# Graph layer: edge attention, linear attention and a mixture of experts

A Trainium2 kernel in raw Bass, and a series of changes to it. Each change is traced through the code, then its result is given.

The kernel runs in phases: edge lists, weight preparation, node projection, attention over edges, and experts. In `attend`, 55 steps each take `SV` = 8 list rows of `CH` = 4 chunks of 128 edges; Pool gathers table rows into `xg[q]`, double-buffered by the parity of the step. ScalarE packs scores, takes exponentials and does part of the weighting, TensorE transposes, looks up and sums through one-hot matrices, and VectorE builds those matrices, keeps the running maximum and adds into `K.acc`. Each compute producer has a count, started at `ONE` by `start_counts`, and consumers wait for `ONE` plus the number of increments they need. `y_d` and `ya_d` start 16 further ahead, which lets Pool gather for two steps before any products exist.

## The inputs

The reference program's inputs, by name, type and shape:

~~~text
x: float32 [6250, 256]
src: int32 [200000]
dst: int32 [200000]
L0_gnn_W: float32 [256, 256]
L0_gnn_att_src: float32 [4, 64]
L0_gnn_att_dst: float32 [4, 64]
L0_mix_W_qkv: float32 [256, 768]
L0_mix_b_qkv: float32 [768]
L0_mix_W_out: float32 [256, 256]
L0_mix_b_out: float32 [256]
L0_ffn_Wr: float32 [256, 8]
L0_ffn_br: float32 [8]
L0_ffn_W1: float32 [8, 256, 256]
L0_ffn_b1: float32 [8, 256]
L0_ffn_g1: float32 [8, 256]
L0_ffn_be1: float32 [8, 256]
L0_ffn_m1: float32 [8, 256]
L0_ffn_v1: float32 [8, 256]
L0_ffn_W2: float32 [8, 256, 256]
L0_ffn_b2: float32 [8, 256]
L0_ffn_g2: float32 [8, 256]
L0_ffn_be2: float32 [8, 256]
L0_ffn_m2: float32 [8, 256]
L0_ffn_v2: float32 [8, 256]
L0_ffn_Wo: float32 [8, 256, 256]
L0_ffn_bo: float32 [8, 256]
~~~

## The kernel

This version passes the check below. Parts that the changes do not touch are left out, as marked.

~~~python
from contextlib import ExitStack
import numpy as np
import concourse.bass as bass
from concourse import mybir
ALU = mybir.AluOpType
ACT = mybir.ActivationFunctionType
AX = mybir.AxisListType.X
F32 = mybir.dt.float32
BF16 = mybir.dt.bfloat16
I32 = mybir.dt.int32
P = 128
N, D = 6250, 256
HEADS, HD = 4, 64
NB = -(-N // P)
NPAD = NB * P
EDGES = 200000
CH = 4
GE = CH * P
NG = -(-EDGES // GE)
NX = NB - 1
SV = 8
NS = -(-(NG + NX) // SV)
NVT = 448
TT = NVT * CH // P
LROWS = NVT + 1
NODST = 7000
BIG = 1.0e34
HC = HD + 1
RW = HEADS * HC
TW = RW + HEADS
MW = 2 * D + 2
E, LN_EPS, BN_EPS, DIV_EPS, NORM_EPS = 8, 1e-5, 1e-3, 1e-7, 1e-12
IB = 7
NI = NB // IB
IN_ = IB * P
HN = IN_ // 2
SLOPE = 0.2
ONE = 1
C_ID, C_IOTA, C_VALID, C_GLAST, C_THR, C_W = 0, P, 2 * P, 2 * P + NB, 2 * P + NB + 1, 2 * P + NB + 2
def bc(ap, axis, n):
    a = ap.unsqueeze(axis)
    shape = list(a.shape)
    shape[axis] = n
    return a.to_broadcast(shape)
def chain(eng, sem):
    n = [0]
    def link(ins):
        n[0] += 1
        ins.then_inc(sem, 1)
        eng.wait_ge(sem, ONE + n[0])
    return link
def settle(eng, sem):
    eng.sem_inc(sem, 1)
class Mem:
    sems = []
    def __init__(self, nc, ctx):
        self.nc, self.ctx, self.counts = nc, ctx, []
    def sb(self, name, shape, dt=F32):
        return self.ctx.enter_context(self.nc.sbuf_tensor(name, shape, dt))
    def ps(self, name, shape, dt=F32):
        return self.ctx.enter_context(self.nc.psum_tensor(name, shape, dt))
    def sem(self, name):
        Mem.sems.append(self.nc.alloc_semaphore(name=name))
        return Mem.sems[-1]
    def count(self, name):
        self.counts.append(self.sem(name))
        return self.counts[-1]
    def start_counts(self, ahead=()):
        with self.nc.Block() as block:
            @block.gpsimd
            def _(pool):
                for c in self.counts:
                    pool.sem_inc(c, ONE)
                for c, n in ahead:
                    pool.sem_inc(c, n)
# ... lines 76 to 97 left out
def edge_lists(nc, io, dr, K, W):
    with ExitStack() as ctx:
# ... lines 100 to 127 left out
        with nc.Block() as block:
            @block.sync
            def _(sp):
                sp.dma_start(K.cst[:], io["cst"]).then_inc(consts_in, 16)
                sp.dma_start(row[:], io["cst_row"]).then_inc(consts_in, 16)
                sp.dma_start(first_i[:], io["firsts"]).then_inc(first_in, 16)
                for name in ("src", "dst"):
                    sp.dma_start(dr[name][0:NG, :], io[name][0:NG, :]).then_inc(copied, 16)
                    sp.dma_start(dr[name][NG + NX:LROWS, :], io[name][NG + NX:LROWS, :]).then_inc(copied, 16)
                sp.wait_ge(gathered, 32)
                for k, name in enumerate(("src", "dst")):
                    sp.dma_start(dr[name][NG:NG + NX, :], xrows[1:1 + NX, k, :]).then_inc(extra_in, 16)
                sp.wait_ge(copied, 64)
                sp.wait_ge(extra_in, 32)
                flat = {k: dr[k].rearrange("g e -> (g e)") for k in ("src", "dst")}
                for k, (name, ahead) in enumerate((("dst", 0), ("dst", 1), ("src", 0))):
                    sp.dma_start(raw[:, k, :, :], flat[name][ahead:ahead + TT * P * P]
                                 .rearrange("(t p e) -> p t e", p=P, e=P)).then_inc(tile_in, 16)
            @block.scalar
            def _(act):
                for dst, src in W.loads:
                    act.dma_start(dst, src).then_inc(W.loaded, 16)
            @block.gpsimd
            def _(pool):
                pool.wait_ge(idx_ready, ONE + 1)
                for k, name in enumerate(("src", "dst")):
                    pool.indirect_dma_start(xrows[:, k, :], None, io[name],
                                            bass.IndirectOffsetOnAxis(ap=gidx[:, 0:1], axis=0)).then_inc(gathered, 16)
            @block.tensor
            def _(pe):
                pe.wait_ge(ones_set, ONE + 1)
                pe.wait_ge(firsts_f, ONE + 1)
                pe.matmul(ps_row[:, 0:NG], ones[0:1, :], base[0:1, 0:NG], start=True, stop=True).then_inc(first_bc, 1)
                pe.wait_ge(idx_ready, ONE + 1)
                pe.transpose(ps_pen[0:1, 0:P], cnt[:, 2:3], K.cst[:, C_ID:C_ID + P]).then_inc(pen_t, 1)
                pe.wait_ge(rows_ready, ONE + 1)
                pe.matmul(ps_base[:, 0:NVT], ones[0:1, :], base[0:1, :], start=True, stop=True).then_inc(rows_bc, 1)
                pe.matmul(ps_brk[:, 0:NVT], ones[0:1, :], brk[0:1, :], start=True, stop=True).then_inc(rows_bc, 1)
                with pe.Fori(0, TT // 2) as i:
                    for q in range(2):
                        pe.wait_ge(cast, ONE + i * 8 + (4 * q + 4))
                        pe.wait_ge(spread, ONE + i * 6 + 3 * q)
                        for k in range(3):
                            pe.transpose(ps_t[q][:, k * P:(k + 1) * P], rawf[q][:, k, :],
                                         K.cst[:, C_ID:C_ID + P]).then_inc(turned, 1)
            @block.vector
            def _(dve):
# ... lines 175 to 217 left out
                def spreads(q, i):
                    dve.wait_ge(turned, ONE + i * 6 + (3 * q + 3))
                    at = bass.ds(i * (2 * P) + q * P, P)
                    dve.tensor_tensor(K.rel[:, at].rearrange("p (v j) -> p v j", j=CH),
                                      ps_t[q][:, 0:P].rearrange("p (v j) -> p v j", j=CH),
                                      bc(base_bc[:, bass.ds(i * (2 * P // CH) + q * (P // CH), P // CH)], 2, CH),
                                      ALU.subtract).then_inc(spread, 1)
                    dve.tensor_copy(K.ix[:, at], ps_t[q][:, P:2 * P]).then_inc(spread, 1)
                    dve.tensor_copy(K.last[:, at], ps_t[q][:, 2 * P:3 * P]).then_inc(spread, 1)
                casts(0, 0, 0)
                with dve.Fori(0, TT // 2 - 1) as i:
# ... lines 229 to 234 left out
def weights(nc, K, W):
    with ExitStack() as ctx:
# ... lines 237 to 248 left out
        with nc.Block() as block:
            @block.scalar
            def _(act):
                act.wait_ge(var_ready, ONE + 1)
                act.activation(std[:], bnp[:, 8:10, :], ACT.Sqrt).then_inc(std_ready, 1)
            @block.tensor
            def _(pe):
                pe.wait_ge(w_in, len(W.loads) * 16)
                for ch in range(2):
                    for kh in range(2):
                        pe.transpose(ps[ch][:, kh * P:(kh + 1) * P],
                                     wqkv[:, kh, 2 * D + ch * P:2 * D + (ch + 1) * P],
                                     K.cst[:, C_ID:C_ID + P]).then_inc(turned, 1)
                pe.wait_ge(wvt_ready, ONE + 2)
                for mh in range(2):
                    for ch in range(2):
                        pe.matmul(ps[2][:, mh * D:(mh + 1) * D], wvt[:, ch, mh, :], wout[:, ch, :],
                                  start=(ch == 0), stop=(ch == 1)).then_inc(wvo, 1)
                pe.wait_ge(bvr_ready, ONE + 1)
                for ch in range(2):
                    pe.matmul(ps[3][:, 0:D], bvr[:, ch, :], wout[:, ch, :],
                              start=(ch == 0), stop=(ch == 1)).then_inc(bvw, 1)
                pe.wait_ge(bq_ready, ONE + 1)
                for kh in range(2):
                    pe.transpose(ps[4][:, kh * P:(kh + 1) * P], K.bq[:, kh * P:(kh + 1) * P],
                                 K.cst[:, C_ID:C_ID + P]).then_inc(bq_turned, 1)
            @block.vector
            def _(dve):
# ... lines 277 to 294 left out
                dve.engine_nop().then_inc(bq_ready, 1)
                dve.tensor_copy(bvr[:], bc(bvc[:], 2, P)).then_inc(bvr_ready, 1)
                link(dve.tensor_scalar(bnp[:, 8:10, :], bnp[:, 8:10, :], BN_EPS, None, ALU.add))
                dve.engine_nop().then_inc(var_ready, 1)
# ... lines 299 to 305 left out
                for ch in range(2):
                    dve.tensor_copy(wvt[:, ch, :, :], ps[ch][:, 0:D].rearrange("p (a b) -> p a b", b=P)).then_inc(wvt_ready, 1)
                dve.wait_ge(wvo, ONE + 4)
                link(dve.tensor_copy(K.wvo[:], ps[2][:].rearrange("p (a b) -> p a b", b=D)))
# ... lines 310 to 314 left out
def project(nc, io, dr, K):
    with ExitStack() as ctx:
# ... lines 317 to 348 left out
            def zero(c):
                return 0
# ... lines 351 to 358 left out
        with nc.Block() as block:
            @block.sync
            def _(sp):
                def load(q, at):
                    sp.dma_start(x7[q][:], io["x"][bass.ds(at, IN_), :].rearrange("(j p) c -> p j c", p=P)).then_inc(x_in[q], 16)
# ... lines 364 to 389 left out
            @block.gpsimd
            def _(pool):
                pool.memset(k_acc[:], 0.0).then_inc(added, 1)
                pool.memset(kk_acc[:], 0.0).then_inc(added, 1)
                def back(q, t, u, ahead):
                    pool.wait_ge(kn_d, ONE + t(IB) + IB)
                    pool.wait_ge(added, ONE + t(2) + 2)
                    pool.tensor_tensor(k_acc[:], k_acc[:], k7[:], ALU.add).then_inc(added, 1)
                    pool.wait_ge(kk_d, ONE + t(IB) + IB)
                    pool.tensor_tensor(kk_acc[:], kk_acc[:], kk7[:], ALU.add).then_inc(added, 1)
                pipeline(pool, lambda q, t, u: None, back)
            @block.tensor
# ... lines 402 to 445 left out
            def _(act):
                def front(q, t, u):
                    act.wait_ge(var_d, ONE + t(1) + 1)
                    act.activation(var[:, 1, :], var[:, 0, :], ACT.Sqrt).then_inc(std_d, 1)
                def back(q, t, u, ahead):
                    for j in range(IB):
                        act.wait_ge(kb_d, ONE + t(IB) + (j + 1))
                        act.activation(k7[:, j, :], k7[:, j, :], ACT.Square, accum_out=ks7[:, 0, j:j + 1]).then_inc(k2_d, 1)
                        if j == 0:
                            act.wait_ge(rows_stored[q], u(16) + 16)
                            act.wait_ge(init_d, ONE + t(2))
                        act.wait_ge(proj_d, ONE + t(IB) + (j + 1))
                        act.copy(rows7[q][:, j, 0:RW].rearrange("p (h c) -> p h c", c=HC)[:, :, 0:HD],
                                 ps_p[j % 2][:, 0:D].rearrange("p (h c) -> p h c", c=HD))
                        act.copy(rows7[q][:, j, RW:RW + 2 * HEADS], ps_p[j % 2][:, D:D + 2 * HEADS]).then_inc(rows_d, 1)
                    act.wait_ge(rows_d, ONE + t(IB) + IB)
                    act.dma_start(dr["table"][bass.ds(t(IN_), IN_), :].rearrange("(j p) c -> p j c", p=P),
                                  rows7[q][:, :, 0:TW]).then_inc(rows_stored[q], 16)
                    act.wait_ge(added, ONE + t(2) + 2)
                    for j in range(IB):
                        act.wait_ge(kn_d, ONE + t(IB) + (j + 1))
                        act.activation(kk7[:, j, :], k7[:, j, :], ACT.Square).then_inc(kk_d, 1)
                        if j == 0 and ahead:
                            front(*ahead)
                pipeline(act, front, back)
                act.wait_ge(fin, ONE + 2)
                act.activation(ssb[:, 4:6], ssb[:, 2:4], ACT.Sqrt).then_inc(end_sq, 1)
            @block.vector
            def _(dve):
# ... lines 475 to 496 left out
                def turn(q, t, u):
                    dve.wait_ge(xnt_stored[q], u(16) + 16)
                    for j in range(IB):
                        dve.wait_ge(turned, ONE + t(IB) + (j + 1))
                        dve.tensor_copy(xnt7[q][:, j, :, :].rearrange("p k n -> p (k n)"), ps_t[j % 2][:, 0:2 * P]).then_inc(xnt_d, 1)
                def front(q, t, u):
                    for j in range(IB):
# ... lines 504 to 507 left out
                def back(q, t, u, ahead):
# ... lines 509 to 522 left out
                    dve.wait_ge(r2_d, ONE + t(1) + 1)
                    dve.tensor_tensor(ks7[:, 1, :], ks7[:, 2, :], K.cst[:, bass.ds(t(IB) + C_VALID, IB)], ALU.mult).then_inc(r3_d, 1)
                    dve.wait_ge(r3_d, ONE + t(1) + 1)
                    for j in range(IB):
# ... lines 527 to 541 left out
                dve.wait_ge(sums_d, ONE + NI * IB)
                dve.tensor_copy(att[:], ps_a[:].rearrange("p (a b) -> p a b", b=D)).then_inc(fin, 1)
                dve.wait_ge(col_mm, ONE + 4)
                dve.tensor_copy(ssb[:, 0:4], ps_s[:, 0:4]).then_inc(fin, 1)
                link(dve.memset(K.kvw[:, :, D:D + 1], 1.0))
                dve.wait_ge(end_sq, ONE + 1)
                link(dve.tensor_scalar(ssb[:, 6:8], ssb[:, 4:6], NORM_EPS, float(N) ** 0.5, ALU.max, ALU.mult))
                link(dve.reciprocal(ssb[:, 6:8], ssb[:, 6:8]))
                dve.wait_ge(end_mm, ONE + 4)
                for mh in range(2):
                    link(dve.scalar_tensor_tensor(K.kvw[:, mh, 0:D], K.bvw[:], ssb[:, mh:mh + 1], ps_p[mh][:, 0:D],
                                                  ALU.mult, ALU.add))
                    link(dve.tensor_scalar(K.kvw[:, mh, 0:D], K.kvw[:, mh, 0:D], ssb[:, 6 + mh:7 + mh], None, ALU.mult))
def attend(nc, dr, K):
    with ExitStack() as ctx:
        m = Mem(nc, ctx)
        xg = [m.sb(f"xg{q}", [P, SV, CH, TW]) for q in range(2)]
        idx = [m.sb(f"idx{q}", [P, SV * CH], I32) for q in range(2)]
        spacer = m.sb("spacer", [P, P])
        hot = [m.sb(f"hot{q}", [P, SV, CH, P], BF16) for q in range(2)]
        hotw = [m.sb(f"hotw{q}", [P, CH, P]) for q in range(2)]
        hot_t = m.sb("hot_t", [P, SV, CH * P], BF16)
        y = [m.sb(f"y{q}", [P, CH, RW]) for q in range(2)]
        dlist = [m.sb(f"dlist{q}", [HEADS * SV, GE], I32) for q in range(2)]
        dbig = m.sb("dbig", [HEADS * SV, GE])
        step_ = m.sb("seg_step", [HEADS * SV, GE])
        asrc = m.sb("asrc", [P, CH, HEADS, SV])
        fmax = m.sb("fmax", [HEADS * SV, GE])
        tails = m.sb("tails", [P, 2, SV, CH, HEADS])
        tail = m.sb("tail", [P, SV, CH, 3 * HEADS + 1], BF16)
        pair_rest = m.sb("pair_rest", [P, 2, HEADS * SV])
        pair = m.sb("pair", [P, 3, 2 * HEADS, SV], BF16)
        st = m.sb("st", [P, 4 + 3 * HEADS * SV])
        sv_ = m.sb("sv", [P, HEADS * SV])
        gone = m.sb("gone", [P, SV])
        zz = m.sb("zz", [P, 4, HEADS * SV])
        fo = m.sb("fo", [P, HEADS * SV])
        sc = m.sb("sc", [P, SV * CH * HEADS])
        w = m.sb("w", [P, SV * CH, HEADS])
        ps_t, ps_fm, ps_l, ps_q = (m.ps(n, [P, 512]) for n in ("ps_at", "ps_fm", "ps_l", "ps_q"))
        NM = 3 * HEADS + 1
        ps_f, ps_m = ps_fm[:, 0:CH * HEADS * SV], ps_fm[:, CH * HEADS * SV:CH * HEADS * SV + SV * NM]
        xb = m.sb("xb", [P, 2, P])
        q2t, q4t = m.sb("q2t", [P, 2, P]), m.sb("q4t", [P, 2, P])
        mixed = m.sb("mixed", [P, MW])
        xb_in, mix_out = m.sem("xb_in"), m.sem("mix_out")
        ps_o = [m.ps(f"ps_o{i}", [P, 2 * CH * P], BF16) for i in range(2)]
        ps_y = [m.ps(f"ps_y{i}", [P, 512]) for i in range(2)]
        got = [[m.sem(f"gathered{q}_{v}") for v in range(SV)] for q in range(2)]
        settled = m.count("settled_a")
        spaced = m.count("spaced")
        dl_in = [m.sem(f"dlist_in{q}") for q in range(2)]
        (idx_d, hot_d, dbig_d, step_d, at_d, fmax_d, ft_d, tail_d, sm_d, loaded, gone_d, sv_d, mx_d, run_d,
         saved, old1, old_d, z_d, lk_d, fa_d, fo_d, ho_d, ht_d, look_d, s1_d, s2_d, s3_d, s4_d, w_d,
         vo_d, qt_d, q2_d, q4_d, mix_d, mixc_d, hotw_d, ya_d, msum_d, tp1_d, tp2_d, tp3_d, pp_d, z1_d, lk1_d,
         y_d, py_d, sc_d, acc_d, as_d) = map(m.count, (
            "idx_staged", "hot_built", "dst_scaled", "segments_done", "asrc_turned", "fmax_done", "fmax_turned",
            "tails_done", "max_summed", "state_loaded", "gone_done", "sv_done", "max_with_state", "running_max",
            "state_saved", "old_shifted", "old_done", "fold_z", "fold_leaky", "fold_arg", "fold_done", "hot_turned",
            "hot_t_done", "looked_up", "score_z", "score_leaky", "score_less", "score_capped",
            "weights_done", "values_copied", "q_turned", "q_squared", "q_fourth", "mix_products", "mix_copied", "hot_widened", "y_done_act", "max_joined", "tail_first", "tail_second", "tail_third",
            "pair_parts", "max_shifted", "max_leaky", "y_done", "y_summed", "acc_scaled", "acc_done", "asrc_packed"))
        YV = CH - 1
        SN, S0, S1, S2 = 1, 1, 1 + HEADS * SV, 1 + 2 * HEADS * SV
        def hv(t, at):
            return t[:, at:at + HEADS * SV].rearrange("p (h v) -> p h v", v=SV)
        def steps(eng, body):
            with eng.Fori(0, NS // 2) as i:
                for q in range(2):
                    body(q, i, lambda k, q=q, i=i: i * (2 * k) + q * k)
            if NS % 2:
                body(0, NS // 2, lambda k: (NS - 1) * k)
        m.start_counts(((mix_out, 16), (y_d, 2 * SV), (ya_d, 2 * SV), (dbig_d, 1)))
        with nc.Block() as block:
            @block.gpsimd
            def _(pool):
                def body(q, i, n):
                    pool.wait_ge(idx_d, ONE + n(1) + 1)
                    for v in range(SV):
                        pool.wait_ge(y_d, ONE + n(SV) + (v + 1))
                        pool.wait_ge(ya_d, ONE + n(SV) + (v + 1))
                        settle(pool, settled)
                        for j in range(CH):
                            c = v * CH + j
                            pool.indirect_dma_start(
                                xg[q][:, v, j, :], None, dr["table"],
                                bass.IndirectOffsetOnAxis(ap=idx[q][:, c:c + 1], axis=0)).then_inc(got[q][v], 16)
                            pool.wait_ge(spaced, ONE + n(SV * CH) + c)
                            settle(pool, settled)
                            pool.memset(spacer[:], 0.0).then_inc(spaced, 1)
                steps(pool, body)
            @block.sync
            def _(sp):
                def body(q, i, n):
                    sp.wait_ge(qt_d, ONE + n(1))
                    settle(sp, settled)
                    sp.dma_start(xb[:].rearrange("p k n -> p (k n)"),
                                 dr["xnt"][bass.ds(n(1), 1)].rearrange("o p c -> (o p) c")).then_inc(xb_in, 16)
                    sp.wait_ge(dbig_d, ONE + n(1))
                    for h in range(HEADS):
                        sp.dma_start(dlist[q][h * SV:(h + 1) * SV, :],
                                     dr["dst"][bass.ds(n(SV), SV), :]).then_inc(dl_in[q], 16)
                    sp.wait_ge(mixc_d, ONE + n(1) + 1)
                    settle(sp, settled)
                    sp.dma_start(dr["mix"][bass.ds(n(P), P), :], mixed[:]).then_inc(mix_out, 16)
                steps(sp, body)
                sp.wait_ge(mix_out, 16 + 16 * NS)
            @block.scalar
            def _(act):
                def body(q, i, n):
# ... lines 652 to 656 left out
                    act.wait_ge(at_d, ONE + n(CH))
                    act.copy(asrc[:], xg[q][:, :, :, RW:TW].rearrange("p v j h -> p j h v")).then_inc(as_d, 1)
                    act.wait_ge(look_d, ONE + n(1))
                    for p in range(SV // 2):
# ... lines 661 to 669 left out
                    act.activation(q4t[:], q2t[:], ACT.Square).then_inc(q4_d, 1)
                    act.copy(mixed[:, D + 2:MW], ps_q[:, D:2 * D]).then_inc(vo_d, 1)
                    for v in range(2):
                        widen(v, q, n)
                    act.wait_ge(mix_d, ONE + n(1) + 1)
                    act.copy(mixed[:, 0:D + 2], ps_q[:, 0:D + 2]).then_inc(mixc_d, 1)
                    act.wait_ge(fa_d, ONE + n(1) + 1)
                    act.wait_ge(acc_d, ONE + n(SV))
                    act.activation(fo[:], zz[:, 3, :], ACT.Exp).then_inc(fo_d, 1)
                    act.wait_ge(s4_d, ONE + n(1) + 1)
                    act.activation(w[:], sc[:].rearrange("p (c h) -> p c h", h=HEADS), ACT.Exp).then_inc(w_d, 1)
                    for v in range(SV):
                        if v >= 2:
                            widen(v, q, n)
                        act.wait_ge(w_d, ONE + n(1) + 1)
                        act.wait_ge(py_d, ONE + n(SV) + max(v - 1, 0))
                        for h in range(HEADS):
                            at = slice(h * HC, (h + 1) * HC)
# ... lines 688 to 690 left out
                def widen(v, q, n):
                    act.wait_ge(hot_d, ONE + n(4) + 4)
                    act.wait_ge(py_d, ONE + n(SV) + max(v - 1, 0))
                    act.copy(hotw[v % 2][:], hot[q][:, v, :, :]).then_inc(hotw_d, 1)
                steps(act, body)
            @block.tensor
            def _(pe):
                ident = K.cst[:, C_ID:C_ID + P]
                def body(q, i, n):
                    pe.wait_ge(fmax_d, ONE + n(1))
                    pe.wait_ge(as_d, ONE + n(1) + 1)
                    for j in range(CH):
                        pe.transpose(ps_t[0:HEADS * SV, j * P:(j + 1) * P],
                                     asrc[:, j, :, :].rearrange("p h v -> p (h v)"), ident).then_inc(at_d, 1)
                    pe.wait_ge(hot_d, ONE + n(4) + 4)
                    for v in range(SV):
                        p = v // 2
# ... lines 708 to 745 left out
                    for v in range(SV):
                        for j in range(CH):
                            c = v * CH + j
                            for k in range(3):
                                mm = pe.matmul(ps_l[:, c * 8:c * 8 + 8], hot_t[:, v, j * P:(j + 1) * P], pair[:, k, :, v],
                                               start=(k == 0), stop=(k == 2))
                    mm.then_inc(look_d, 1)
                    for v in range(SV):
                        pe.wait_ge(hotw_d, ONE + n(SV) + (v + 1))
                        pe.wait_ge(y_d, ONE + n(SV) + (2 * SV + v + 1))
                        pe.wait_ge(acc_d, ONE + n(SV) + max(v - 1, 0))
                        for j in range(CH):
                            if j == YV:
                                pe.wait_ge(ya_d, ONE + n(SV) + (2 * SV + v + 1))
                            mm = pe.matmul(ps_y[v % 2][:, 0:RW], hotw[v % 2][:, j, :], y[v % 2][:, j, :],
                                           start=(j == 0), stop=(j == CH - 1))
                        mm.then_inc(py_d, 1)
                steps(pe, body)
            @block.vector
            def _(dve):
                dve.memset(st[:], 0.0).then_inc(gone_d, 1)
                dve.wait_ge(gone_d, ONE + 1)
                flat = HEADS * SV
                def build(part, q, at):
                    k = SV // 4
                    rel = K.rel[:, bass.ds(at + part * (k * CH), k * CH)]
                    dve.tensor_tensor(hot[q][:, part * k:(part + 1) * k, :, :].rearrange("p v j n -> p (v j) n"),
                                      bc(K.cstb[:, P:2 * P], 1, k * CH), bc(rel, 2, P), ALU.is_equal).then_inc(hot_d, 1)
                for q in range(2):
                    dve.tensor_copy(idx[q][:], K.ix[:, q * SV * CH:(q + 1) * SV * CH]).then_inc(idx_d, 1)
                for part in range(4):
                    build(part, 0, 0)
                def body(q, i, n):
                    nxt = 1 - q, n(SV * CH) + SV * CH
                    dve.wait_ge(dbig_d, ONE + n(1) + 2)
                    dve.memset(step_[:, 0:1], 0.0).then_inc(step_d, 1)
                    dve.tensor_tensor(step_[:, 1:GE], dbig[:, 0:GE - 1], dbig[:, 1:GE], ALU.subtract).then_inc(step_d, 1)
                    dve.wait_ge(step_d, ONE + n(2) + 2)
                    dve.wait_ge(at_d, ONE + n(CH) + CH)
                    dve.tensor_tensor_scan(fmax[:], step_[:], ps_t[0:flat, :], -BIG, ALU.add, ALU.max).then_inc(fmax_d, 1)
                    words = [dve.value_load(K.blk[0:1, bass.ds(n(2) + k, 1)], min_val=0, max_val=(1 << 24) - 1)
                             for k in range(2)]
                    blk = [nc.s_assert_within(dve.snap((words[v // 4] >> (6 * (v % 4))) & 63), 0, NB - 1, skip_runtime_bounds_check_because="destinations are nodes")
                           for v in range(SV)]
                    last = K.last[:, bass.ds(n(SV * CH), SV * CH)].rearrange("p (v j) -> p v j", j=CH)
                    dve.wait_ge(ft_d, ONE + n(CH) + CH)
                    dve.wait_ge(sm_d, ONE + n(1))
                    kept = ps_f[:, 0:CH * flat].rearrange("p (j h v) -> p h v j", h=HEADS, v=SV)
                    parts = [tail[:, :, :, k * HEADS:(k + 1) * HEADS] for k in range(3)]
                    dve.tensor_tensor(parts[0].rearrange("p v j h -> p h v j"), kept, bc(last, 1, HEADS), ALU.mult).then_inc(tp1_d, 1)
                    dve.tensor_tensor(tails[:, 0].rearrange("p v j h -> p h v j"), kept, bc(last, 1, HEADS), ALU.mult).then_inc(tail_d, 1)
                    dve.tensor_copy(tail[:, :, :, 3 * HEADS], last).then_inc(tail_d, 1)
                    dve.wait_ge(tp1_d, ONE + n(1) + 1)
# ... lines 799 to 811 left out
                    for v in range(SV):
                        dve.tensor_copy(st[:, S1:S1 + 2 * flat].rearrange("p (s v) -> p s v", v=SV)[:, :, v:v + 1],
                                        K.state[:, bass.ds(blk[v], 1), :].rearrange("p o s -> p s o")).then_inc(loaded, 1)
                    dve.wait_ge(loaded, ONE + n(SV) + SV)
                    for _ in split(1, st[:, S2:S2 + flat], n):
# ... lines 817 to 819 left out
                    dve.tensor_reduce(zz[:, 2, :].rearrange("p (h v) -> p h v", v=SV),
                                      pm[:, :, 0:3 * HEADS].rearrange("p v (k h) -> p h v k", h=HEADS), AX, ALU.add).then_inc(msum_d, 1)
                    dve.tensor_scalar(gone[:].unsqueeze(2), pm[:, :, NM - 1:NM], -1.0, BIG, ALU.add, ALU.mult).then_inc(gone_d, 1)
                    dve.wait_ge(gone_d, ONE + n(1) + 2)
                    dve.wait_ge(msum_d, ONE + n(2) + 2)
                    dve.tensor_tensor(sv_[:].rearrange("p (h v) -> p h v", v=SV), hv(zz[:, 2, :], 0),
                                      bc(gone[:], 1, HEADS), ALU.add).then_inc(sv_d, 1)
                    dve.wait_ge(sv_d, ONE + n(1) + 1)
                    dve.tensor_tensor(sv_[:], sv_[:], st[:, S1:S1 + flat], ALU.max).then_inc(mx_d, 1)
# ... lines 829 to 832 left out
                    def save(v):
                        dve.wait_ge(saved, ONE + n(SV) + v)
                        dve.tensor_scalar(K.state[:, bass.ds(blk[v], 1), 0:HEADS].rearrange("p o s -> p s o"),
                                          hv(st, SN)[:, :, v:v + 1], 1.0, None, ALU.mult).then_inc(saved, 1)
                    dve.tensor_tensor(zz[:, 1, :], st[:, SN:SN + flat], st[:, S2:S2 + flat], ALU.add).then_inc(z1_d, 1)
                    dve.tensor_tensor(zz[:, 0, :], st[:, SN - 1:SN - 1 + flat], brk, ALU.add).then_inc(old1, 1)
# ... lines 839 to 851 left out
                    dve.wait_ge(lk_d, ONE + n(1) + 1)
                    dve.wait_ge(fo_d, ONE + n(1))
                    dve.tensor_tensor(zz[:, 3, :], zz[:, 0, :], zz[:, 1, :], ALU.subtract).then_inc(fa_d, 1)
                    next(link)
                    for v in range(SV):
                        save(v)
                    build(2, *nxt)
                    dve.wait_ge(look_d, ONE + n(1) + 1)
                    lk = ps_l[:, 0:SV * CH * 2 * HEADS].rearrange("p (v j s) -> p v j s", j=CH, s=2 * HEADS)
                    scv = sc[:].rearrange("p (v j h) -> p v j h", j=CH, h=HEADS)
                    dve.wait_ge(w_d, ONE + n(1))
                    dve.tensor_tensor(scv, xg[q][:, :, :, RW:TW], lk[:, :, :, HEADS:2 * HEADS], ALU.add).then_inc(s1_d, 1)
                    dve.wait_ge(s1_d, ONE + n(1) + 1)
                    dve.scalar_tensor_tensor(sc[:], sc[:], SLOPE, sc[:], ALU.mult, ALU.max).then_inc(s2_d, 1)
                    dve.wait_ge(s2_d, ONE + n(1) + 1)
                    dve.tensor_tensor(scv, scv, lk[:, :, :, 0:HEADS], ALU.subtract).then_inc(s3_d, 1)
                    dve.wait_ge(s3_d, ONE + n(1) + 1)
                    dve.tensor_scalar(sc[:], sc[:], 0.0, None, ALU.min).then_inc(s4_d, 1)
                    dve.wait_ge(w_d, ONE + n(1) + 1)
                    dve.wait_ge(fo_d, ONE + n(1) + 1)
                    for v in range(SV + 1):
                        if v < SV:
                            dve.wait_ge(py_d, ONE + n(SV) + max(v - 1, 0))
                            dve.tensor_tensor(y[v % 2][:, 0:YV].rearrange("p j (h c) -> p j h c", c=HC),
                                              xg[q][:, v, 0:YV, 0:RW].rearrange("p j (h c) -> p j h c", c=HC),
                                              bc(w[:, v * CH:v * CH + YV, :], 3, HC), ALU.mult).then_inc(y_d, 1)
                        if v == 1:
                            build(3, *nxt)
                            build(0, *nxt)
                        if v > 0:
                            scale(v - 1, blk[v - 1], n)
                            add_up(v - 1, blk[v - 1], n)
                def split(k, src, n):
                    part = [pair[:, t, k * HEADS:(k + 1) * HEADS, :].rearrange("p h v -> p (h v)") for t in range(3)]
                    rest, done = pair_rest[:, k, :], 8 if k == 0 else 4
                    yield dve.tensor_copy(part[0], src).then_inc(pp_d, 1)
                    dve.wait_ge(pp_d, ONE + n(8) + (done - 3))
                    yield dve.tensor_tensor(rest, src, part[0], ALU.subtract).then_inc(pp_d, 1)
                    dve.wait_ge(pp_d, ONE + n(8) + (done - 2))
                    yield dve.tensor_copy(part[1], rest).then_inc(pp_d, 1)
                    dve.wait_ge(pp_d, ONE + n(8) + (done - 1))
                    yield dve.tensor_tensor(part[2], rest, part[1], ALU.subtract).then_inc(pp_d, 1)
                def sums(blk):
                    return K.acc[:, bass.ds(blk, 1), :].rearrange("p o (h c) -> p (o h) c", c=HC)
                def scale(v, blk, n):
                    dve.wait_ge(acc_d, ONE + n(SV) + v)
                    dve.tensor_tensor(sums(blk), sums(blk), bc(hv(fo, 0)[:, :, v], 2, HC), ALU.mult).then_inc(sc_d, 1)
                def add_up(v, blk, n):
                    dve.wait_ge(sc_d, ONE + n(SV) + (v + 1))
                    dve.wait_ge(py_d, ONE + n(SV) + (v + 1))
                    dve.tensor_tensor(sums(blk), sums(blk), ps_y[v % 2][:, 0:RW].rearrange("p (h c) -> p h c", c=HC), ALU.add).then_inc(acc_d, 1)
                steps(dve, body)
def experts(nc, io, dr, K):
    with ExitStack() as ctx:
        m = Mem(nc, ctx)
        w1 = m.sb("w1", [P, 2, E, D])
        w2 = m.sb("w2", [P, 2, E, D])
        wo = m.sb("wo", [P, 2, E, D])
        h1 = m.sb("h1", [P, 2, IN_])
        h2 = m.sb("h2", [P, 2, IN_])
        zt = [m.sb(f"zt{q}", [P, 2, IN_]) for q in range(2)]
        yb = [m.sb(f"yb{q}", [P, IB, D]) for q in range(2)]
        x7 = m.sb("x7e", [P, IB, D])
        q7 = m.sb("q7", [P, IB, D])
        t7 = m.sb("t7", [P, IB, MW])
# ... lines 917 to 922 left out
        mv = m.sb("mv_e", [P, IB, 2])
        ps_h = [m.ps(f"ps_h{i}", [P, 512]) for i in range(4)]
        ps_y = [m.ps(f"ps_ye{i}", [P, 512]) for i in range(2)]
        ps_n = [m.ps(f"ps_n{i}", [P, 512]) for i in range(2)]
# ... lines 927 to 932 left out
        S = {k: m.count("s_" + k) for k in names.split()}
        HALF = (IB + 1) // 2
        NPR = 2 * IB
        HB = 8
# ... lines 937 to 951 left out
        with nc.Block() as block:
            @block.sync
            def _(sp):
                def node(k, q, t, before):
                    if k == 0:
                        if before:
                            sp.wait_ge(S["z_done"], ONE + t(IB))
                            settle(sp, S["settled_e"])
                            sp.wait_ge(S["node_products"], ONE + t(NPR))
                            settle(sp, S["settled_e"])
                        sp.dma_start(t7[:], dr["mix"][bass.ds(t(IN_), IN_), :].rearrange("(j p) c -> p j c", p=P)).then_inc(mix_in, 16)
                        sp.dma_start(x7[:], io["x"][bass.ds(t(IN_), IN_), :].rearrange("(j p) c -> p j c", p=P)).then_inc(x_in, 16)
                        if not before:
                            sp.dma_start(bo[:].rearrange("p e d -> p (e d)"),
                                         io["b_o"].rearrange("e d -> (e d)").partition_broadcast(P)).then_inc(bo_in, 16)
                            for e in range(E):
                                for dst, name in ((w1, "w1"), (w2, "w2"), (wo, "wo")):
                                    sp.dma_start(dst[:, :, e, :], io[name][:, :, e, :]).then_inc(w_in[e], 16)
                def expert(e, q, t):
                    if e == E - 1:
                        sp.wait_ge(S["expert_added"], ONE + t(E * IB) + E * IB)
                        sp.dma_start(io["out"][bass.ds(t(IN_), IN_), :].rearrange("(j p) c -> p j c", p=P), yb[q][:]).then_inc(out_d, 16)
                        sp.wait_ge(out_d, t(16) + 16)
                        sp.sem_inc(S["stored"], 1)
                stages(sp, node, expert)
                sp.wait_ge(out_d, 16 * NI)
# ... lines 978 to 1022 left out
            def _(act):
                def product(k, j, t):
                    act.wait_ge(S["node_products"], ONE + t(NPR) + ((k - 3) * IB + j + 1))
                def node(k, q, t, before):
                    if k == 0:
                        act.wait_ge(mix_in, t(16) + 16)
                        act.activation(small[:, 2, :].unsqueeze(2), t7[:, :, D + 1:D + 2], ACT.Sqrt).then_inc(S["q_root"], 1)
                    elif k == 3:
                        act.wait_ge(S["var_done_e"], ONE + t(1) + 1)
                        act.activation(small[:, 9, :], small[:, 8, :], ACT.Sqrt).then_inc(S["std_done_e"], 1)
                        for j in range(IB):
                            product(k, j, t)
                            act.copy(zt[q][:, :, j * P:(j + 1) * P], ps_n[((k - 3) * IB + j) % 2][:, 0:D].rearrange("p (k n) -> p k n", n=P)).then_inc(S["node_reads"], 1)
                    elif k == 4:
                        act.wait_ge(S["lg_less"], ONE + t(1) + 1)
                        act.activation(lg[:], lg[:], ACT.Exp).then_inc(S["lg_exp"], 1)
                def expert(e, q, t):
                    done = t(E * HB) + (e * HB)
                    for layer in range(2):
                        for half in range(2):
                            for mh in range(2):
                                g = layer * 4 + half * 2 + mh
                                act.wait_ge(S["hidden_products"], ONE + done + (g + 1))
                                c = 2 * e + mh
                                act.activation((h1, h2)[layer][:, mh, half * HN:(half + 1) * HN], ps_h[g % 4][:, 0:HN],
                                               ACT.Relu, bias=K.bnb[:, layer, c:c + 1], scale=K.bns[:, layer, c:c + 1])\
                                   .then_inc(S["hidden_done"], 1)
                stages(act, node, expert)
            @block.vector
            def _(dve):
                def product(k, j, t):
                    dve.wait_ge(S["node_products"], ONE + t(NPR) + ((k - 3) * IB + j + 1))
                def bank(k, j):
                    return ps_n[((k - 3) * IB + j) % 2]
                def step(name, t, ins):
                    ins.then_inc(S[name], 1)
                    dve.wait_ge(S[name], ONE + t(1) + 1)
                def node(k, q, t, before):
# ... lines 1061 to 1070 left out
                    elif k in (1, 2):
# ... lines 1072 to 1076 left out
                        for j in range(HALF) if k == 1 else range(HALF, IB):
# ... lines 1078 to 1081 left out
                            dve.tensor_tensor(q7[:, j, :].rearrange("p (h c) -> p h c", c=HD),
                                              a.rearrange("p o (h c) -> p (o h) c", c=HC)[:, :, 0:HD],
                                              bc(den[:, j, :], 2, HD), ALU.mult).then_inc(S["gat_done"], 1)
                            dve.wait_ge(S["z_based"], ONE + t(IB) + (j + 1))
                            dve.wait_ge(S["mix_scaled"], ONE + t(IB) + (j + 1))
# ... lines 1087 to 1108 left out
                    elif k == 4:
# ... lines 1110 to 1113 left out
                        step("lg_max", t, dve.tensor_reduce(small[:, 3, :], lg[:], AX, ALU.max))
                        dve.tensor_tensor(lg[:], lg[:], bc(small[:, 3, :], 2, E), ALU.subtract).then_inc(S["lg_less"], 1)
                        dve.wait_ge(S["lg_exp"], ONE + t(1) + 1)
                        step("lg_sum", t, dve.tensor_reduce(small[:, 4, :], lg[:], AX, ALU.add))
                        step("lg_rec", t, dve.reciprocal(small[:, 6, :], small[:, 4, :]))
                        dve.tensor_tensor(wts[q][:], lg[:], bc(small[:, 6, :], 2, E), ALU.mult).then_inc(S["wts_done"], 1)
                    elif k in (5, 6):
                        if k == 5:
# ... lines 1122 to 1141 left out
def graph_layer(nc, io):
    with ExitStack() as ctx:
        m = Mem(nc, ctx)
        Mem.sems = []
        dr = {"src": nc.dram_tensor("list_src", [LROWS, GE], I32).ap(),
              "dst": nc.dram_tensor("list_dst", [LROWS, GE], I32).ap(),
              "table": nc.dram_tensor("edge_table", [NPAD, TW], F32).ap(),
              "xnt": nc.dram_tensor("xn_turned", [NS, P, D], F32).ap(),
              "mix": nc.dram_tensor("mix_rows", [NS * P, MW], F32).ap()}
# ... lines 1151 to 1160 left out
        with ExitStack() as lists:
# ... lines 1162 to 1167 left out
            with ExitStack() as early:
# ... lines 1169 to 1171 left out
                with ExitStack() as given:
                    W = Given(Mem(nc, given), io, K)
# ... lines 1174 to 1179 left out
def kernel(**inputs):
# ... lines 1181 to 1183 left out
    def rows(w):
        return np.ascontiguousarray(w.reshape(2, P, -1).transpose(1, 0, 2))
    def expert_rows(w):
        return np.ascontiguousarray(w.reshape(E, 2, P, D).transpose(2, 1, 0, 3))
    def channels(v):
        return v.reshape(E, 2, P).transpose(2, 0, 1).reshape(P, 2 * E)
# ... lines 1190 to 1216 left out
    io = {k: nc.dram_tensor(f"in_{k}", v.shape, mybir.dt.from_np(v.dtype), kind="ExternalInput").ap()
          for k, v in given.items()}
    io["out"] = nc.dram_tensor("out_x", (NPAD, D), F32, kind="ExternalOutput").ap()
# ... lines 1220 to 1223 left out
~~~

## The check

Each version is built for the chip and then run in the instruction-level simulator with its race detector on. The run must end, and the outputs must be finite and agree with the reference within bounds. A version can fail by a data race (a PSUM bank conflict among them), a semaphore race, a deadlock, NaN or inf, wrong values, a read of memory that it has not written, or a refusal by the build. The simulator fills memory that was never written with NaN and refuses most reads of bytes that still belong to an earlier tile.

## Change 1, to the kernel above

~~~diff
--- before.py
+++ after.py
@@ -589,7 +589,6 @@
         ps_y = [m.ps(f"ps_y{i}", [P, 512]) for i in range(2)]
         got = [[m.sem(f"gathered{q}_{v}") for v in range(SV)] for q in range(2)]
         settled = m.count("settled_a")
-        spaced = m.count("spaced")
         dl_in = [m.sem(f"dlist_in{q}") for q in range(2)]
         (idx_d, hot_d, dbig_d, step_d, at_d, fmax_d, ft_d, tail_d, sm_d, loaded, gone_d, sv_d, mx_d, run_d,
          saved, old1, old_d, z_d, lk_d, fa_d, fo_d, ho_d, ht_d, look_d, s1_d, s2_d, s3_d, s4_d, w_d,
@@ -626,9 +625,6 @@
                             pool.indirect_dma_start(
                                 xg[q][:, v, j, :], None, dr["table"],
                                 bass.IndirectOffsetOnAxis(ap=idx[q][:, c:c + 1], axis=0)).then_inc(got[q][v], 16)
-                            pool.wait_ge(spaced, ONE + n(SV * CH) + c)
-                            settle(pool, settled)
-                            pool.memset(spacer[:], 0.0).then_inc(spaced, 1)
                 steps(pool, body)
             @block.sync
             def _(sp):
~~~

The change drops the `spaced` semaphore and, after each gather in the pool's loop of `attend`, the wait on it, the `settle` call and the memset of `spacer`. Two things are to be checked: whether every read of `xg[q]` still follows all `CH` gathers counted on `got[q][v]`, and whether each gather remains ordered after the earlier uses of `idx[q]` and `xg[q]` without `spaced`.

Each pass of the `for j` loop issues one gather into `xg[q][:, v, j, :]` that carries `.then_inc(got[q][v], 16)`, so four chunks still raise `got[q][v]` by 64 per step. `spaced` rose by one per memset of `spacer`. The Trainium skill's page "DMA: Bandwidth & Descriptors" states that, of a DMA's count, only the full 16 shows that all its data has landed. A memset count could not order a reader of `xg[q]` behind a gather, and the `got` increments are unchanged.

Before the four gathers of a slot `v` in step n, Pool has waited for `idx_d` at `ONE + n(1) + 1` and for `y_d` and `ya_d` at `ONE + n(SV) + (v + 1)`. `start_counts` puts the last two 16 ahead, so they ask for 8(n - 2) + v + 1 products: slot `v` of two steps earlier, the previous step on this `q`.

The deleted wait held Pool behind its own memsets, which write `spacer` and touch neither `idx[q]` nor `xg[q]`. The gathers lose no order that they need.

Verdict: it passes the check.

Result: the version passed the check.

## Change 2, to the kernel above

~~~diff
--- before.py
+++ after.py
@@ -578,9 +578,13 @@
         fo = m.sb("fo", [P, HEADS * SV])
         sc = m.sb("sc", [P, SV * CH * HEADS])
         w = m.sb("w", [P, SV * CH, HEADS])
-        ps_t, ps_fm, ps_l, ps_q = (m.ps(n, [P, 512]) for n in ("ps_at", "ps_fm", "ps_l", "ps_q"))
+        ps_t, ps_fml, ps_q, ps_v = (m.ps(n, [P, 512]) for n in ("ps_at", "ps_fml", "ps_q", "ps_v"))
         NM = 3 * HEADS + 1
-        ps_f, ps_m = ps_fm[:, 0:CH * HEADS * SV], ps_fm[:, CH * HEADS * SV:CH * HEADS * SV + SV * NM]
+        FF, FM = CH * HEADS * SV, CH * HEADS * SV + SV * NM
+        ps_f, ps_m, ps_l = ps_fml[:, 0:FF], ps_fml[:, FF:FM], ps_fml[:, FM:FM + SV * CH * 2 * HEADS]
+        iota = ps_v[:, 0:P]
+        w_v = ps_v[:, P:P + SV * CH * HEADS].rearrange("p (c h) -> p c h", h=HEADS)
+        fo_v = ps_v[:, P + SV * CH * HEADS:P + SV * CH * HEADS + HEADS * SV]
         xb = m.sb("xb", [P, 2, P])
         q2t, q4t = m.sb("q2t", [P, 2, P]), m.sb("q4t", [P, 2, P])
         mixed = m.sb("mixed", [P, MW])
~~~

The change moves `ps_l` into one PSUM tensor, `ps_fml`, beside `ps_f` and `ps_m`, and defines the views `iota`, `w_v` and `fo_v` in a new tensor `ps_v`. Two things are to be checked: whether no TensorE write to `ps_fml` can overlap a VectorE read of that bank, and whether no `start` flag there clears the written-bits of an unfinished group.

`ps_f` is columns 0 to 127 of `ps_fml`, `ps_m` the 104 from 128, and `ps_l` the 256 from 232, ending at 488 of 512: one 2 KiB bank. The matmuls into `ps_l` read `pair[:, k, :, v]`. Its first `HEADS` columns come from `split` with `k == 0`, advanced by `next(link)`, which VectorE issues after both `kept` products and after the `gone_d` and `msum_d` waits that end its reads of `ps_m`. In the other direction, `ps_f` needs the next step's `fmax`, whose scan VectorE issues after its waits on `s1_d` and `s3_d`, the two reads of `ps_l`. `ps_f` and `ps_m` shared a bank already.

Each `ps_l` group is three matmuls in a row, `start=(k == 0)` to `stop=(k == 2)`. The Trainium skill's page "PSUM — Partial Sum Buffer" says that such a start clears bits over the whole bank and leaves data. By then `ps_m` has been summed and read, and each earlier `ps_l` group has stopped, so no open group loses its bits.

`ps_v` replaces the freed tensor, so eight banks are used still.

Verdict: it passes the check.

Result: the version passed the check.

## Change 3, on top of change 2

~~~diff
--- before.py
+++ after.py
@@ -557,7 +557,6 @@
         m = Mem(nc, ctx)
         xg = [m.sb(f"xg{q}", [P, SV, CH, TW]) for q in range(2)]
         idx = [m.sb(f"idx{q}", [P, SV * CH], I32) for q in range(2)]
-        spacer = m.sb("spacer", [P, P])
         hot = [m.sb(f"hot{q}", [P, SV, CH, P], BF16) for q in range(2)]
         hotw = [m.sb(f"hotw{q}", [P, CH, P]) for q in range(2)]
         hot_t = m.sb("hot_t", [P, SV, CH * P], BF16)
@@ -593,18 +592,17 @@
         ps_y = [m.ps(f"ps_y{i}", [P, 512]) for i in range(2)]
         got = [[m.sem(f"gathered{q}_{v}") for v in range(SV)] for q in range(2)]
         settled = m.count("settled_a")
-        spaced = m.count("spaced")
         dl_in = [m.sem(f"dlist_in{q}") for q in range(2)]
         (idx_d, hot_d, dbig_d, step_d, at_d, fmax_d, ft_d, tail_d, sm_d, loaded, gone_d, sv_d, mx_d, run_d,
          saved, old1, old_d, z_d, lk_d, fa_d, fo_d, ho_d, ht_d, look_d, s1_d, s2_d, s3_d, s4_d, w_d,
          vo_d, qt_d, q2_d, q4_d, mix_d, mixc_d, hotw_d, ya_d, msum_d, tp1_d, tp2_d, tp3_d, pp_d, z1_d, lk1_d,
-         y_d, py_d, sc_d, acc_d, as_d) = map(m.count, (
+         y_d, py_d, sc_d, acc_d, as_d, iota_d, wv_d, fov_d) = map(m.count, (
             "idx_staged", "hot_built", "dst_scaled", "segments_done", "asrc_turned", "fmax_done", "fmax_turned",
             "tails_done", "max_summed", "state_loaded", "gone_done", "sv_done", "max_with_state", "running_max",
             "state_saved", "old_shifted", "old_done", "fold_z", "fold_leaky", "fold_arg", "fold_done", "hot_turned",
             "hot_t_done", "looked_up", "score_z", "score_leaky", "score_less", "score_capped",
             "weights_done", "values_copied", "q_turned", "q_squared", "q_fourth", "mix_products", "mix_copied", "hot_widened", "y_done_act", "max_joined", "tail_first", "tail_second", "tail_third",
-            "pair_parts", "max_shifted", "max_leaky", "y_done", "y_summed", "acc_scaled", "acc_done", "asrc_packed"))
+            "pair_parts", "max_shifted", "max_leaky", "y_done", "y_summed", "acc_scaled", "acc_done", "asrc_packed", "iota_set", "weights_spread", "fold_spread"))
         YV = CH - 1
         SN, S0, S1, S2 = 1, 1, 1 + HEADS * SV, 1 + 2 * HEADS * SV
         def hv(t, at):
@@ -630,9 +628,6 @@
                             pool.indirect_dma_start(
                                 xg[q][:, v, j, :], None, dr["table"],
                                 bass.IndirectOffsetOnAxis(ap=idx[q][:, c:c + 1], axis=0)).then_inc(got[q][v], 16)
-                            pool.wait_ge(spaced, ONE + n(SV * CH) + c)
-                            settle(pool, settled)
-                            pool.memset(spacer[:], 0.0).then_inc(spaced, 1)
                 steps(pool, body)
             @block.sync
             def _(sp):
@@ -769,12 +764,14 @@
             def _(dve):
                 dve.memset(st[:], 0.0).then_inc(gone_d, 1)
                 dve.wait_ge(gone_d, ONE + 1)
+                dve.tensor_copy(iota, K.cst[:, C_IOTA:C_IOTA + P]).then_inc(iota_d, 1)
+                dve.wait_ge(iota_d, ONE + 1)
                 flat = HEADS * SV
                 def build(part, q, at):
                     k = SV // 4
                     rel = K.rel[:, bass.ds(at + part * (k * CH), k * CH)]
                     dve.tensor_tensor(hot[q][:, part * k:(part + 1) * k, :, :].rearrange("p v j n -> p (v j) n"),
-                                      bc(K.cstb[:, P:2 * P], 1, k * CH), bc(rel, 2, P), ALU.is_equal).then_inc(hot_d, 1)
+                                      bc(iota, 1, k * CH), bc(rel, 2, P), ALU.is_equal).then_inc(hot_d, 1)
                 for q in range(2):
                     dve.tensor_copy(idx[q][:], K.ix[:, q * SV * CH:(q + 1) * SV * CH]).then_inc(idx_d, 1)
                 for part in range(4):
@@ -871,8 +868,12 @@
                     dve.tensor_tensor(scv, scv, lk[:, :, :, 0:HEADS], ALU.subtract).then_inc(s3_d, 1)
                     dve.wait_ge(s3_d, ONE + n(1) + 1)
                     dve.tensor_scalar(sc[:], sc[:], 0.0, None, ALU.min).then_inc(s4_d, 1)
+                    dve.wait_ge(fo_d, ONE + n(1) + 1)
+                    dve.tensor_copy(fo_v, fo[:]).then_inc(fov_d, 1)
                     dve.wait_ge(w_d, ONE + n(1) + 1)
-                    dve.wait_ge(fo_d, ONE + n(1) + 1)
+                    dve.tensor_copy(w_v, w[:]).then_inc(wv_d, 1)
+                    dve.wait_ge(wv_d, ONE + n(1) + 1)
+                    dve.wait_ge(fov_d, ONE + n(1) + 1)
                     for v in range(SV + 1):
                         if v < SV:
                             dve.wait_ge(py_d, ONE + n(SV) + max(v - 1, 0))
~~~

The change removes `spacer` and `spaced`, makes `build` compare against an `iota` copied into `ps_v`, and copies `fo` and `w` into `fo_v` and `w_v`. Two things are to be checked: whether the gathers into `xg[q]` stay ordered against their readers without `spaced`, and whether `build` gets from `iota` the values `K.cstb` gave, written before its first read.

Four gathers per `v` still add 16 each to `got[q][v]`, while `spaced` counted memsets of `spacer`, whose completion shows nothing about a DMA's data. Before them Pool waits for `y_d` and `ya_d` at `ONE + n(SV) + (v + 1)`. With both 16 ahead, step n needs 8(n - 2) + v + 1 products, so slot `v` of the last step on this `q` has been consumed. Neither order used `spaced`.

`C_IOTA` is `P`, so the copy reads columns 128 to 255 of `K.cst`, the range that `K.cstb[:, P:2 * P]` named. It fills columns 0 to 127 of `ps_v` in fp32, which is exact for 0 to 127. The copy takes `iota_d` to `ONE + 1`, and VectorE waits for that before the first `build`. `w_v` begins at column 128 and `fo_v` at 256, so later copies leave `iota` whole. `build` has one PSUM input, since `rel` is in SBUF.

The wait on `fo_d` now precedes `w_d`. ScalarE raises them in that order, and `fa_d` and `s4_d` are already raised, so no circle forms.

Verdict: it passes the check.

Result: the version passed the check.

## Change 4, on top of change 3

~~~diff
--- before.py
+++ after.py
@@ -592,6 +592,7 @@
         ps_y = [m.ps(f"ps_y{i}", [P, 512]) for i in range(2)]
         got = [[m.sem(f"gathered{q}_{v}") for v in range(SV)] for q in range(2)]
         settled = m.count("settled_a")
+        spaced = m.count("spaced")
         dl_in = [m.sem(f"dlist_in{q}") for q in range(2)]
         (idx_d, hot_d, dbig_d, step_d, at_d, fmax_d, ft_d, tail_d, sm_d, loaded, gone_d, sv_d, mx_d, run_d,
          saved, old1, old_d, z_d, lk_d, fa_d, fo_d, ho_d, ht_d, look_d, s1_d, s2_d, s3_d, s4_d, w_d,
@@ -879,7 +880,7 @@
                             dve.wait_ge(py_d, ONE + n(SV) + max(v - 1, 0))
                             dve.tensor_tensor(y[v % 2][:, 0:YV].rearrange("p j (h c) -> p j h c", c=HC),
                                               xg[q][:, v, 0:YV, 0:RW].rearrange("p j (h c) -> p j h c", c=HC),
-                                              bc(w[:, v * CH:v * CH + YV, :], 3, HC), ALU.mult).then_inc(y_d, 1)
+                                              bc(w_v[:, v * CH:v * CH + YV, :], 3, HC), ALU.mult).then_inc(y_d, 1)
                         if v == 1:
                             build(3, *nxt)
                             build(0, *nxt)
@@ -900,7 +901,7 @@
                     return K.acc[:, bass.ds(blk, 1), :].rearrange("p o (h c) -> p (o h) c", c=HC)
                 def scale(v, blk, n):
                     dve.wait_ge(acc_d, ONE + n(SV) + v)
-                    dve.tensor_tensor(sums(blk), sums(blk), bc(hv(fo, 0)[:, :, v], 2, HC), ALU.mult).then_inc(sc_d, 1)
+                    dve.tensor_tensor(sums(blk), sums(blk), bc(hv(fo_v, 0)[:, :, v], 2, HC), ALU.mult).then_inc(sc_d, 1)
                 def add_up(v, blk, n):
                     dve.wait_ge(sc_d, ONE + n(SV) + (v + 1))
                     dve.wait_ge(py_d, ONE + n(SV) + (v + 1))
~~~

The change allocates `spaced` without using it, and makes VectorE's `y` products read `w_v` and `scale` read `fo_v`, both in `ps_v`. Two things are to be checked: whether each step's copies into `w_v` and `fo_v` are ordered after the previous step's last reads and before the new ones, and whether each of these instructions takes at most one tensor input from PSUM.

The `y` product with `v` = 7 is the step's last read of `w_v` and raises `y_d`. TensorE's matmul for that slot waits for `y_d` at `ONE + n(SV) + (2 * SV + v + 1)` and then raises `py_d`, and `add_up` waits for `py_d` at `ONE + n(SV) + (v + 1)`. VectorE leaves the step only behind that read. Each `scale`, the reader of `fo_v`, raises `sc_d`, and `add_up` waits for that count too, so all eight reads are complete. The next step's copies follow both waits. After them VectorE waits for `wv_d` and `fov_d` at `ONE + n(1) + 1`, one increment per step each, before its first product.

The product takes `xg[q]` from SBUF and `w_v` from PSUM and writes `y` in SBUF. `scale` takes `sums(blk)`, a view of `K.acc` in SBUF, and `fo_v` from PSUM. Each has one PSUM input. The fp32 copies keep the values, and the slices cover the same 32 by 4 and 32 elements.

`spaced` only receives `ONE` from `start_counts`, and Pool's loop does not wait on it.

Verdict: it passes the check.

Result: the version passed the check.

## Change 5, on top of change 3

~~~diff
--- before.py
+++ after.py
@@ -764,8 +764,6 @@
             def _(dve):
                 dve.memset(st[:], 0.0).then_inc(gone_d, 1)
                 dve.wait_ge(gone_d, ONE + 1)
-                dve.tensor_copy(iota, K.cst[:, C_IOTA:C_IOTA + P]).then_inc(iota_d, 1)
-                dve.wait_ge(iota_d, ONE + 1)
                 flat = HEADS * SV
                 def build(part, q, at):
                     k = SV // 4
@@ -879,7 +877,7 @@
                             dve.wait_ge(py_d, ONE + n(SV) + max(v - 1, 0))
                             dve.tensor_tensor(y[v % 2][:, 0:YV].rearrange("p j (h c) -> p j h c", c=HC),
                                               xg[q][:, v, 0:YV, 0:RW].rearrange("p j (h c) -> p j h c", c=HC),
-                                              bc(w[:, v * CH:v * CH + YV, :], 3, HC), ALU.mult).then_inc(y_d, 1)
+                                              bc(w_v[:, v * CH:v * CH + YV, :], 3, HC), ALU.mult).then_inc(y_d, 1)
                         if v == 1:
                             build(3, *nxt)
                             build(0, *nxt)
@@ -900,7 +898,7 @@
                     return K.acc[:, bass.ds(blk, 1), :].rearrange("p o (h c) -> p (o h) c", c=HC)
                 def scale(v, blk, n):
                     dve.wait_ge(acc_d, ONE + n(SV) + v)
-                    dve.tensor_tensor(sums(blk), sums(blk), bc(hv(fo, 0)[:, :, v], 2, HC), ALU.mult).then_inc(sc_d, 1)
+                    dve.tensor_tensor(sums(blk), sums(blk), bc(hv(fo_v, 0)[:, :, v], 2, HC), ALU.mult).then_inc(sc_d, 1)
                 def add_up(v, blk, n):
                     dve.wait_ge(sc_d, ONE + n(SV) + (v + 1))
                     dve.wait_ge(py_d, ONE + n(SV) + (v + 1))
~~~

The change removes VectorE's copy into `iota` with its wait on `iota_d`, and makes the `y` products read `w_v` and `scale` read `fo_v`. Two things are to be checked: whether the `iota` columns of `ps_v` hold the node numbers before `build` first reads them, and whether `w_v` and `fo_v` are rewritten only after the previous step's last reads.

`iota` is `ps_v[:, 0:P]`, columns 0 to 127. The copies into `ps_v` that remain are `dve.tensor_copy(w_v, w[:])`, columns 128 to 255, and `dve.tensor_copy(fo_v, fo[:])`, columns 256 to 287. Neither touches the first 128, and both stand inside `body`. VectorE's stream begins with the memset of `st`, its wait, and two copies into `idx`. Then `build(part, 0, 0)` runs, with `bc(iota, 1, k * CH)` as an operand, before any step.

`attend` holds eight PSUM tensors of 2 KiB per partition: `ps_t`, `ps_fml`, `ps_q`, `ps_v`, two `ps_o` and two `ps_y`. They fill all eight banks, so they lie over the banks of earlier phases, such as the `ps_p` pair of `project`. Unwritten, the `iota` columns of `ps_v` are still an earlier tensor's bytes, and on a chip `build` would compare `rel` with that stale data.

For `w_v` and `fo_v`, `add_up`'s waits on `py_d` and `sc_d` end each step's reads before the next copies. The failure comes earlier: the first `build` reads `ps_v` before `attend` has written anything there.

Verdict: it reads memory that it has not written, or goes out of bounds.

Result: the version read memory that it had not written, or went out of bounds.

~~~text
RuntimeError: Attempt to read data for psum tensor ps_v (id: 23) accessed memory that's potentially conflicting with
  - ps_p1 (line 61, 
~~~
